# A change to a kernel

A Trainium2 kernel in raw Bass. Each change is traced through the code before it is run; then its result is given, and at the end why.

## The inputs

From the reference program:

~~~python
kernel_name = 'mk_sandwich_d2_jaxref_r8_3f8e07'
~~~

The reference program's inputs, by name, type and shape:

~~~text
L0_attn_x: float32 [1, 2048, 128]
L0_attn_w_qkv: float32 [384, 128]
L0_attn_w_proj: float32 [128, 128]
L0_attn_b_proj: float32 [128]
L0_ffn_gate_w: float32 [8, 128]
L0_ffn_expert_w: float32 [8, 128, 128]
L1_attn_Wq: float32 [128, 128]
L1_attn_bq: float32 [128]
L1_attn_Wk: float32 [128, 128]
L1_attn_bk: float32 [128]
L1_attn_Wv: float32 [128, 128]
L1_attn_bv: float32 [128]
L1_attn_Wo: float32 [128, 128]
L1_attn_bo: float32 [128]
L1_ffn_w_router: float32 [128, 8]
L1_ffn_w_gating: float32 [128, 8]
L1_ffn_w_gate: float32 [8, 128, 512]
L1_ffn_w_up: float32 [8, 128, 512]
L1_ffn_w_down: float32 [8, 512, 128]
~~~

## The kernel

This version passes the check below. Parts that the changes do not touch are left out, as marked.

~~~python
import concourse.bass as bass
from concourse import mybir
from contextlib import ExitStack
FP32 = mybir.dt.float32
BF16 = mybir.dt.bfloat16
ALU = mybir.AluOpType
ACT = mybir.ActivationFunctionType
AX = mybir.AxisListType
P = 128
N = 2048
NT = N // P
C = 512
NC = N // C
TC = C // P
H = 16
HD = P // H
SCALE = HD ** -0.5
NE = 8
# ... lines 19 to 23 left out
PARTS = 3
ROWS = PARTS * PARTS * HD
NAT_ROWS = 96
SHIFT_ROW = 96
T_ROWS = SHIFT_ROW + PARTS
class Chain:
    def __init__(self, sem):
        self.sem, self.n, self.turn, self.per, self.start = sem, 0, None, 0, 0
    def enter(self, turn, per):
        self.turn, self.per, self.start = turn, per, self.n
    def leave(self, turns):
        assert self.n - self.start == self.per, (self.n - self.start, self.per)
        self.n, self.turn = self.start + self.per * turns, None
    def value(self):
        return self.n if self.turn is None else self.turn * self.per + self.n
def sandwich(nc, x_in, w_qkv, w_proj, b_proj, gate_w, expert_w, Wq, bq, Wk, bk, Wv, bv, Wo, bo,
             w_router, w_gating, w_gate, w_up, w_down, out):
    ctx = ExitStack()
    with ctx:
        def sb(name, shape, dt=FP32):
            return ctx.enter_context(nc.sbuf_tensor(name, shape, dt))
        sems = {}
        def sem(name):
            if name not in sems:
                sems[name] = ctx.enter_context(nc.semaphore(name))
            return sems[name]
        X = sb("X", [P, NT, P])
        XN = sb("XN", [P, NT, P])
        XT = sb("XT", [P, N])
        ON = sb("ON", [P, NT, P])
        ident = sb("ident", [P, P])
        identb = sb("identb", [P, P], BF16)
        mask_nat = sb("mask_nat", [P, P], BF16)
        mask_t = sb("mask_t", [P, P], BF16)
        WT = sb("WT", [P, 16, P])
        gateT = sb("gateT", [P, NE])
        rgw = sb("rgw", [P, 2, NE])
        bias_bc = sb("bias_bc", [P, 3, P])
        bias_qk = sb("bias_qk", [P, 2])
        Wg = sb("Wg", [P, NE, F])
        Wu = sb("Wu", [P, NE, F])
# ... lines 65 to 82 stand in the diff
        expo = sb("expo", [P, NT, 2, NE])
        lred = sb("lred", [P, NT, 2])
        linv = sb("linv", [P, NT, 2])
        cw = sb("cw", [P, NT, NE])
        cwT = sb("cwT", [P, P])
        tie = sb("tie", [P, TC, NE])
        sc_max = sb("sc_max", [P, TC])
        sc_hit = sb("sc_hit", [P, TC, NE])
        onehot = sb("onehot", [P, TC, NE])
        A = sb("A", [P, 20480])
        V = A[:, 0:2048].rearrange("p (t h d) -> p t h d", t=NT, h=H)
        VH = [A[:, 2048 + 512 * s:2560 + 512 * s].rearrange("p (t d) -> p t d", t=NT)
              for s in range(2)]
        QS = [A[:, 8192 + 1024 * s:8192 + 1024 * (s + 1)].bitcast(BF16) for s in range(2)]
        KS = [A[:, 10240 + 1024 * s:10240 + 1024 * (s + 1)].bitcast(BF16) for s in range(2)]
        QP = A[:, 12288:15360].bitcast(BF16).rearrange("p (a n) -> p a n", a=PARTS)
        KP = A[:, 15360:18432].bitcast(BF16).rearrange("p (a n) -> p a n", a=PARTS)
        QF = [A[:, 18432 + C * i:18432 + C * (i + 1)] for i in range(2)]
        QR = [A[:, 19456 + C * i:19456 + C * (i + 1)] for i in range(2)]
# ... lines 102 to 105 left out
        HB = [A[:, 8192 + C * i:8192 + C * (i + 1)] for i in range(4)]
        SG = [A[:, 10240 + C * i:10240 + C * (i + 1)] for i in range(4)]
        XC = [A[:, 12288 + C * i:12288 + C * (i + 1)] for i in range(2)]
# ... lines 109 to 111 left out
        PS = ctx.enter_context(nc.psum_tensor("PS", [P, 8 * C], FP32))
        def bank(i, n=1):
            return PS[:, i * C:(i + n) * C]
        QD = [nc.dram_tensor(f"q_parts{l}", (PARTS, P, N), BF16, kind="Internal").ap() for l in range(2)]
        KD = [nc.dram_tensor(f"k_parts{l}", (PARTS, P, N), BF16, kind="Internal").ap() for l in range(2)]
        CD = nc.dram_tensor("cw_rows", (NE, N), FP32, kind="Internal").ap()
        link_sem = sem("dve_link")
        link_chain = Chain(link_sem)
        var_chain, std_chain = Chain(sem("var_ready")), Chain(sem("std_ready"))
        act_norms = [Chain(sem("var_ready")), Chain(sem("std_ready"))]
        def dve_link(dve, ins):
            link_chain.n += 1
            ins.then_inc(link_chain.sem, 1)
            dve.wait_ge(link_chain.sem, link_chain.value())
        def hold_wait():
            nc.vector.tensor_copy(held[:, 1:2], held[:, 0:1])
        def dve_norm(dve, src, ready=None):
            hold_wait()
            for t in range(TC):
                ins = nc.vector.bn_stats(stats[:, t, :], src(t))
            dve_link(dve, ins)
# ... lines 133 to 135 left out
            dve_link(dve, ins)
            var_chain.n += 1
            nc.vector.tensor_scalar(var_eps[:, :], mv[:, :, 1], LN_EPS, None, ALU.add).then_inc(var_chain.sem, 1)
            std_chain.n += 1
            dve.wait_ge(std_chain.sem, std_chain.value())
            dve_link(dve, nc.vector.reciprocal(rstd[:, :], std[:, :]))
        def dve_scale(dst, src, t):
            return nc.vector.tensor_scalar(dst, src, mv[:, t, 0:1], rstd[:, t:t + 1],
                                           ALU.subtract, ALU.mult)
        def act_std(act):
# ... lines 146 to 148 left out
            act.wait_ge(v.sem, v.value())
# ... lines 150 to 152 left out
        def chunk_of(buf, c):
            return buf[:, bass.ds(c * TC, TC), :]
        def cols(c, t=0, n=C):
            return bass.ds(c * C + t * P, n)
        def loop(eng, chains, per, turns=NC):
            class L:
                def __enter__(s):
                    s.f = eng.Fori(0, turns)
                    i = s.f.__enter__()
                    for ch, p in zip(chains, per):
                        ch.enter(i, p)
                    return i
                def __exit__(s, *a):
                    for ch in chains:
                        if a[0] is None:
# ... lines 168 to 179 stand in the diff
                    pieces = []
                    for k in range(k0, min(k0 + 2 * C, n), C):
                        w = min(C, n - k)
# ... lines 183 to 208 stand in the diff
            def steps(self, n):
                return self.g * (2 * STEPS[self.l]) + n
# ... lines 211 to 433 stand in the diff
                q = bass.AP(QD[l].tensor, head * (HD * N) + a * P * N, [[0, PARTS], [N, HD], [1, N]])
                k = bass.AP(KD[l].tensor, head * (HD * N), [[P * N, PARTS], [N, HD], [1, N]])
# ... lines 436 to 459 stand in the diff
                for t in range(TC):
                    ins = dve_scale(tile_of(XN, c, t), tile_of(X, c, t), t)
                ins.then_inc(sem(f"xn_ready{l}"), 1)
            with loop(dve, [link_chain], [6]) as c:
                for i, parts in ((0, QP), (1, KP)):
                    dve.wait_ge(sem(f"qk_biased{l}"), c * 2 + (i + 1))
                    p = [parts[:, a, cols(c)] for a in range(PARTS)]
                    dve_link(dve, nc.vector.tensor_copy(p[0], QF[i]))
                    dve_link(dve, nc.vector.tensor_tensor(QR[i], QF[i], p[0], ALU.subtract))
                    dve_link(dve, nc.vector.tensor_copy(p[1], QR[i]))
                    nc.vector.tensor_tensor(p[2], QR[i], p[1], ALU.subtract).then_inc(sem(f"parts_ready{l}"), 1)
                dve.wait_ge(sem(f"v_ready{l}"), c + 1)
                dst = V[:, bass.ds(c * TC, TC), :, 0:HD]
                src = bank(3).rearrange("p (t h d) -> p t h d", t=TC, h=H)
                if l == 0:
                    ins = nc.vector.tensor_copy(dst, src)
                else:
                    b = bias_bc[:, 1, :].rearrange("p (h d) -> p h d", h=H).unsqueeze(1).broadcast_to((P, TC, H, HD))
                    ins = nc.vector.tensor_tensor(dst, src, b, ALU.add)
                ins.then_inc(sem(f"v_taken{l}"), 1)
        def pe_transposes(src, b):
            for t in range(TC):
                ins = nc.tensor.transpose(PS[:, b * C + t * P:b * C + (t + 1) * P], src(t), ident[:, :])
            return ins
        def pe_front(pe, l):
            for c in range(NC):
# ... lines 486 to 489 left out
                for i, w in ((0, W_Q[l]), (1, W_K[l])):
                    pe.wait_ge(sem(f"qk_biased{l}"), c * 2)
                    nc.tensor.matmul(bank(1 + i), WT[:, w, :], XT[:, cols(c)], start=True, stop=True)\
                        .then_inc(sem(f"qk_ready{l}"), 1)
                pe.wait_ge(sem(f"v_taken{l}"), c)
                for t in range(TC):
                    ins = nc.tensor.matmul(PS[:, 3 * C + t * P:3 * C + (t + 1) * P], XT[:, cols(c, t, P)],
                                           WT[:, W_V[l], :], start=True, stop=True)
                ins.then_inc(sem(f"v_ready{l}"), 1)
        def act_front(act, l):
            with loop(act, act_norms, [1, 1]) as c:
                act_std(act)
            with act.Fori(0, NC) as c:
                act.wait_ge(sem(f"x_transposed{l}"), c + 1)
                nc.scalar.copy(XT[:, cols(c)], bank(0)).then_inc(sem(f"xt_ready{l}"), 1)
                for i in range(2):
                    act.wait_ge(sem(f"qk_ready{l}"), c * 2 + (i + 1))
                    act.wait_ge(sem(f"parts_ready{l}"), c * 2)
                    if l == 0:
                        ins = nc.scalar.copy(QF[i], bank(1 + i))
                    else:
                        ins = nc.scalar.activation(QF[i], bank(1 + i), ACT.Identity, bias=bias_qk[:, i:i + 1])
                    ins.then_inc(sem(f"qk_biased{l}"), 1)
        def sp_front(sp, l):
            with sp.Fori(0, NC) as c:
                for i, (parts, dst) in enumerate(((QP, QD[l]), (KP, KD[l]))):
                    sp.wait_ge(sem(f"parts_ready{l}"), c * 2 + (i + 1))
                    sp.dma_start(dst[:, :, cols(c)].rearrange("a p n -> p a n"), parts[:, :, cols(c)])\
                        .then_inc(sem(f"parts_stored{l}"), 16)
        def pe_project(pe, l):
            pe.wait_ge(asem(l, "o_used"), H * NC)
            for c in range(NC):
                pe.wait_ge(sem(f"ot_ready{l}"), c)
                pe_transposes(lambda t: tile_of(ON, c, t), 0).then_inc(sem(f"ot_transposed{l}"), 1)
                pe.wait_ge(sem(f"ot_ready{l}"), c + 1)
                pe.wait_ge(sem(f"y_taken{l}"), c)
                for t in range(TC):
                    ins = nc.tensor.matmul(PS[:, C + t * P:C + (t + 1) * P], XT[:, cols(c, t, P)],
                                           WT[:, W_O[l], :], start=True, stop=True)
                ins.then_inc(sem(f"y_ready{l}"), 1)
        def act_project(act, l):
            with loop(act, act_norms, [1, 1]) as c:
                act.wait_ge(sem(f"ot_transposed{l}"), c + 1)
                nc.scalar.copy(XT[:, cols(c)], bank(0)).then_inc(sem(f"ot_ready{l}"), 1)
                act_std(act)
        def dve_project(dve, l):
            bias = bias_bc[:, 0 if l == 0 else 2, :].unsqueeze(1).broadcast_to((P, TC, P))
            with loop(dve, [link_chain, var_chain, std_chain], [5, 1, 1]) as c:
                dve.wait_ge(sem(f"y_ready{l}"), c + 1)
                ins = nc.vector.tensor_tensor(chunk_of(XN, c), bank(1).rearrange("p (t n) -> p t n", t=TC), bias,
# ... lines 540 to 549 left out
        def dve_pick(dve):
# ... lines 551 to 555 left out
            with loop(dve, [link_chain, var_chain, std_chain], [4 + 2 * TC + 5, 1, 1]) as c:
# ... lines 557 to 567 left out
                for t in range(TC):
# ... lines 569 to 571 left out
                    nc.vector.tensor_tensor(picked, b, oh, ALU.mult).then_inc(sem("pick_taken"), 1)
# ... lines 573 to 599 left out
        def act_pick(act):
            with loop(act, act_norms, [1, 1]) as c:
                act_std(act)
            with loop(act, act_norms, [1, 1]) as c:
                act.wait_ge(sem("pick_transposed"), c + 1)
                nc.scalar.copy(XT[:, cols(c)], bank(0)).then_inc(sem("pick_xt"), 1)
                act_std(act)
        def dve_mix(dve):
# ... lines 608 to 617 left out
            nc.vector.tensor_tensor(logit[:, :, :, :], lg, bc(lred[:, :, :]), ALU.subtract).then_inc(sem("mix_shifted"), 1)
# ... lines 619 to 626 left out
            nc.vector.tensor_tensor(cw[:, :, :], cw[:, :, :], lred[:, :, 1].unsqueeze(2).broadcast_to((P, NT, NE)),
                                    ALU.mult).then_inc(sem("mix_cw"), 1)
# ... lines 629 to 636 left out
        def dve_mix_chunk(dve, cc, k):
            c = cc * 2 + k
            def weighted(e):
# ... lines 640 to 645 left out
                nc.vector.tensor_tensor(XC[e % 2], XT[:, cols(c)], CWB[k][:, e, :], ALU.mult).then_inc(sem("mix_xc"), 1)
            weighted(0)
            for i in range(32):
# ... lines 649 to 654 left out
                nc.vector.tensor_tensor(HB[i % 4], SG[i % 4], bank(4 + i % 2), ALU.mult).then_inc(sem("mix_h"), 1)
            dve.wait_ge(sem("mix_back"), c + 1)
            nc.vector.tensor_copy(chunk_of(XN, c), bank(0).rearrange("p (t n) -> p t n", t=TC)).then_inc(sem("mix_got"), 1)
# ... lines 658 to 662 left out
            nc.vector.tensor_tensor(chunk_of(X, c), chunk_of(X, c), chunk_of(XN, c), ALU.add).then_inc(sem("x_final"), 1)
        def act_mix(act):
            with loop(act, act_norms, [1, 1]) as c:
                act_std(act)
            with act.Fori(0, NC) as c:
                act.wait_ge(sem("mix_transposed"), c + 1)
                nc.scalar.copy(XT[:, cols(c)], bank(0)).then_inc(sem("mix_xt"), 1)
# ... lines 670 to 674 left out
            nc.scalar.copy(cwT[:, :], bank(0)[:, 0:P]).then_inc(sem("cw_rows"), 1)
            with loop(act, act_norms, [1, 1]) as c:
                for i in range(32):
# ... lines 678 to 680 left out
                    nc.scalar.activation(SG[i % 4], bank(2 + i % 2), ACT.Silu).then_inc(sem("mix_silu"), 1)
                act.wait_ge(sem("mix_down"), c * 32 + 32)
                nc.scalar.copy(o_sb[:, 0, :], bank(6)).then_inc(sem("mix_out"), 1)
                act_std(act)
        def pe_mix(pe):
            for c in range(NC):
# ... lines 687 to 690 left out
                for t in range(TC):
                    ins = nc.tensor.matmul(PS[:, bass.ds(c * (TC * 2 * NE) + (C + t * 2 * NE), 2 * NE)],
# ... lines 693 to 696 left out
            nc.tensor.transpose(bank(0)[:, 0:P], cw[:, :, :].rearrange("p t e -> p (t e)"), ident[:, :])\
                .then_inc(sem("cw_transposed"), 1)
            with pe.Fori(0, NC) as c:
                def down(i):
# ... lines 701 to 704 left out
                    nc.tensor.matmul(bank(6), Wd[:, i, :], HB[i % 4], start=i == 0, stop=i == 31)\
                        .then_inc(sem("mix_down"), 1)
                for i in range(32):
                    e, f = divmod(i, FB)
                    pe.wait_ge(sem("mix_silu"), c * 32 + (i - 1 if i >= 2 else 0))
                    nc.tensor.matmul(bank(2 + i % 2), Wg[:, e, f * P:(f + 1) * P], XT[:, cols(c)], start=True, stop=True)\
# ... lines 711 to 714 left out
                    nc.tensor.matmul(bank(4 + i % 2), Wu[:, e, f * P:(f + 1) * P], XC[e % 2], start=True, stop=True)\
# ... lines 716 to 722 left out
                pe_transposes(lambda t: o_sb[:, 0, t * P:(t + 1) * P], 0).then_inc(sem("mix_back"), 1)
        def sp_mix(sp):
            sp.wait_ge(sem("x_transposed1"), NC)
            sp.wait_ge(asem(1, "o_used"), H * NC)
            sp.dma_start(Wd[:, :, :], w_down.rearrange("e (f p) h -> p (e f) h", p=P)).then_inc(sem("wd_loaded"), 16)
            sp.wait_ge(sem("cw_rows"), 1)
            for t in range(NT):
                sp.dma_start(CD[:, t * P:(t + 1) * P], cwT[t * NE:(t + 1) * NE, :]).then_inc(sem("cw_stored"), 16)
            sp.wait_ge(sem("cw_stored"), NT * 16)
            out_v = out[0].rearrange("(t p) d -> p t d", p=P)
            def load(c):
                if c >= 2:
                    sp.wait_ge(sem("mix_xc"), 1 + (c - 1) * NE)
                src = bass.AP(CD.tensor, c * C, [[0, P], [N, NE], [1, C]])
                sp.dma_start(CWB[c % 2], src).then_inc(sem(f"cw_loaded{c % 2}"), 16)
            load(0)
            load(1)
            for c in range(NC):
# ... lines 741 to 743 left out
                sp.dma_start(out_v[:, c * TC:(c + 1) * TC, :], chunk_of(X, c)).then_inc(sem("stored"), 16)
# ... lines 745 to 748 left out
        def _(sp):
            sp.dma_start(X[:, :, :], x_in[0].rearrange("(t p) d -> p t d", p=P)).then_inc(sem("x_loaded"), 16)
# ... lines 751 to 755 left out
            for i, b in enumerate((b_proj, bv, bo)):
                sp.dma_start(bias_bc[:, i, :], b.partition_broadcast(P)).then_inc(sem("b_loaded"), 16)
            for i, b in enumerate((bq, bk)):
                sp.dma_start(bias_qk[:, i:i + 1], b.rearrange("(p a) -> p a", a=1)).then_inc(sem("b_loaded"), 16)
            for i, w in enumerate((w_router, w_gating)):
                sp.dma_start(rgw[:, i, :], w).then_inc(sem("b_loaded"), 16)
            sp.dma_start(Wg[:, :, :], w_gate.rearrange("e h f -> h e f")).then_inc(sem("wgu_loaded"), 16)
            sp.dma_start(Wu[:, :, :], w_up.rearrange("e h f -> h e f")).then_inc(sem("wgu_loaded"), 16)
            sp_front(sp, 0)
            sp_attention(sp, 0)
            sp_front(sp, 1)
            sp_attention(sp, 1)
            sp_mix(sp)
        @block.gpsimd
        def _(pool):
            nc.gpsimd.memset(ident[:, :], 0.0).then_inc(sem("zeroed"), 1)
# ... lines 772 to 778 stand in the diff
            nc.gpsimd.affine_select(out=mask_nat[:, :], in_=mask_nat[:, :], compare_op=ALU.is_ge, fill=MASKED, base=0,
                                    pattern=[[-1, P]], channel_multiplier=1).then_inc(sem("consts"), 1)
            nc.gpsimd.affine_select(out=mask_t[:, :], in_=mask_t[:, :], compare_op=ALU.is_ge, fill=MASKED, base=0,
                                    pattern=[[1, P]], channel_multiplier=-1).then_inc(sem("consts"), 1)
            for e in range(NE):
                nc.gpsimd.memset(tie[:, :, e], float(NE - e)).then_inc(sem("consts"), 1)
            for s in range(2):
                nc.gpsimd.memset(VH[s], 0.0).then_inc(sem("v_zeroed"), 1)
                pool.wait_ge(sem("v_zeroed"), s + 1)
                nc.gpsimd.memset(VH[s][:, :, HD], 1.0).then_inc(sem("pads"), 1)
                nc.gpsimd.memset(QS[s], 0.0).then_inc(sem("pads"), 1)
                nc.gpsimd.memset(KS[s], 0.0).then_inc(sem("ks_zeroed"), 1)
                pool.wait_ge(sem("ks_zeroed"), s + 1)
                nc.gpsimd.memset(KS[s][SHIFT_ROW:P, :], 1.0).then_inc(sem("ks_ones"), 1)
                pool.wait_ge(sem("ks_ones"), s + 1)
            nc.gpsimd.memset(probs_diag[:, :, :], 0.0).then_inc(sem("pads"), 1)
# ... lines 795 to 798 left out
        def _(act):
            for b in range(4):
                act.wait_ge(sem("w_transposed"), b + 1)
                nc.scalar.copy(WT[:, 4 * b:4 * b + 4, :].rearrange("p b c -> p (b c)"), bank(b + 1))\
                    .then_inc(sem("w_ready"), 1)
            act.wait_ge(sem("w_transposed"), 5)
            nc.scalar.copy(gateT[:, :], bank(5)[:, 0:NE]).then_inc(sem("w_ready"), 1)
# ... lines 806 to 808 left out
            act_attention(act, 0)
# ... lines 810 to 812 left out
            act_attention(act, 1)
# ... lines 814 to 816 left out
        def _(dve):
# ... lines 818 to 832 left out
        def _(pe):
            pe.wait_ge(sem("consts"), CONSTS)
            pe.wait_ge(sem("w_loaded"), 8 * 16)
            for b in range(4):
                for i in range(4):
                    ins = nc.tensor.transpose(PS[:, (b + 1) * C + i * P:(b + 1) * C + (i + 1) * P], raw[:, 4 * b + i, :],
                                              ident[:, :])
                ins.then_inc(sem("w_transposed"), 1)
            nc.tensor.transpose(bank(5)[:, 0:NE], raw_gate, ident[0:NE, 0:NE]).then_inc(sem("w_transposed"), 1)
# ... lines 842 to 856 left out
def kernel(**inputs):
# ... lines 858 to 862 left out
    for name in INS:
        a = np.ascontiguousarray(inputs[name])
        arrays[f"in_{name}"] = a
        args.append(nc.dram_tensor(f"in_{name}", a.shape, mybir.dt.from_np(a.dtype), kind="ExternalInput").ap())
# ... lines 867 to 870 left out
~~~

## The check

Each version is built for the chip and then run in the instruction-level simulator with its race detector on. The run must end, and the outputs must be finite and agree with the reference within bounds. A version can fail by a data race, a semaphore race, a deadlock, NaN or inf, wrong values, a read of memory that it has not written, or a refusal by the build. The simulator fills memory that was never written with NaN and refuses most reads of bytes that still belong to an earlier tile. The race detector takes semaphore waits and drains, with what follows from them, as order. Queue order serves between TensorE's matmuls and transposes, except in the row-tile case below; on another engine it does not order a compute instruction's write after an earlier compute instruction's read, whatever the distance. It also counts as data races, when nothing orders them, two engines on one PSUM bank and 32-partition quadrant, reads included; two matmuls from different row tiles of one tiling mode into one bank and quadrant; and two Pool instructions in which different Q7 cores both read or both write the same 16 partitions, the cores being counted from each operand's start partition. A wait on an engine's compute instruction covers its earlier compute instructions. Most reads of SBUF or PSUM bytes last written under another tensor's name are refused, padding included.

## Change 1, to the kernel above

~~~diff
--- before.py
+++ after.py
@@ -65,18 +65,19 @@
         probs = sb("probs", [P, 4, C])
         probs_diag = sb("probs_diag", [P, TC, C])
         o_sb = sb("o_sb", [P, 2, C])
-        max_row = sb("max_row", [P, 2, P], BF16)
+        max_row = sb("max_row", [P, 4, P], BF16)
         stats = sb("stats", [P, TC, 6])
         held = sb("held", [P, 2])
         mv = sb("mv", [P, TC, 2])
         var_eps = sb("var_eps", [P, TC])
         std = sb("std", [P, TC])
         rstd = sb("rstd", [P, TC])
-        mx = sb("mx", [P, 2, TC, 2])
+        mx = sb("mx", [P, 4, TC, 2])
+        neg = sb("neg", [P, 2, TC])
+        zeros = sb("zeros", [P, 2, TC])
         neg_max = sb("neg_max", [P, TC])
         rest1 = sb("rest1", [P, TC])
-        rest2 = sb("rest2", [P, TC])
-        max_parts = sb("max_parts", [P, 2, PARTS, TC], BF16)
+        max_parts = sb("max_parts", [P, 4, PARTS, TC], BF16)
         osum = sb("osum", [P, TC, HD + 1])
         oinv = sb("oinv", [P, TC])
         logit = sb("logit", [P, NT, 2, NE])
@@ -168,12 +169,18 @@
                             ch.leave(turns)
                     return s.f.__exit__(*a)
             return L()
-        def key_tiles(l, c):
-            return NT if l == 0 else TC * (c + 1)
-        ORDER = [[0, 1, 2, 3], [0, 3, 1, 2]]
-        LEAD = 2
-        def max_items(l, c):
-            items = []
+        ORDER = [[0, 1, 2, 3], [3, 2, 1, 0]]
+        LEAD = 3
+        TURN = 2 * NC
+        OPERANDS = 2 * PARTS * 16
+        def chunk(l, j):
+            return ORDER[l][j % NC]
+        def key_tiles(l, j):
+            return NT if l == 0 else TC * (chunk(l, j) + 1)
+        def steps_before(l, j):
+            return sum(key_tiles(l, u) for u in range(j))
+        def max_items(l, j):
+            items, c = [], chunk(l, j)
             for t in range(TC):
                 n = N if l == 0 else (TC * c + t + 1) * P
                 for s, k0 in enumerate(range(0, n, 2 * C)):
@@ -183,26 +190,24 @@
                         pieces.append((k, w, l == 1 and k + w == n))
                     items.append((t, s, pieces))
             return items
-        SLOTS = [[2, 2, 2, 2], [1, 1, 2, 2]]
-        STEPS = [sum(key_tiles(l, c) for c in range(NC)) for l in range(2)]
-        ITEMS = [sum(len(max_items(l, c)) for c in range(NC)) for l in range(2)]
-        def units(l, pair_first, pair_last):
-            order, res, step = ORDER[l], [], 0
-            item0 = [0]
-            for j in range(2 * NC + LEAD):
-                item0.append(item0[-1] + len(max_items(l, order[j % NC])))
-            for j in range(2 * NC):
-                c = order[j % NC]
-                v = j + LEAD
-                ahead = None if pair_last and v >= 2 * NC else (v // NC, order[v % NC], item0[v])
-                res.append((j, j // NC, c, step, ahead))
-                step += key_tiles(l, c)
-            return res
-        def o_pos(l, c, nitems):
-            at = 3
-            return at, sum(1 for k in range(nitems) if k * key_tiles(l, c) // max(nitems, 1) < at)
-        def m_pos(l, c):
-            return 8 if key_tiles(l, c) > 8 else key_tiles(l, c)
+        def items_before(l, j):
+            return sum(len(max_items(l, u)) for u in range(j))
+        def slots(l, j):
+            return 2 if l == 0 or chunk(l, j) >= 2 else 1
+        def ahead(l, j, last):
+            return [] if last and j + LEAD >= TURN else max_items(l, j + LEAD)
+        def items_at(l, j, n, i):
+            return [r for r in range(n) if r * key_tiles(l, j) // n == i]
+        def out_step(l, j):
+            return 3 if key_tiles(l, j) == TC else 5
+        def row_events(l, j, last):
+            ev = [[[(10, 2)]] * NC, [[(6, 1), (11, 2)], [(8, 2)], [(6, 2)], []]][l][j % NC]
+            return [(at, j + d) for at, d in ev if not (last and j + d >= TURN)]
+        def row_bank(l, v):
+            return 6 + (v % 2 if l == 1 and v % NC == 1 else (v + 1) % 2)
+        ROWS_AHEAD = [2, 1]
+        STEPS = [steps_before(l, NC) for l in range(2)]
+        ITEMS = [items_before(l, NC) for l in range(2)]
         class Turn:
             def __init__(self, l, g):
                 self.l, self.g = l, g
@@ -211,223 +216,224 @@
             def items(self, n):
                 return self.g * (2 * ITEMS[self.l]) + n
             def units(self, n):
-                return self.g * (2 * NC) + n
+                return self.g * TURN + n
+            def halves(self, n):
+                return self.g * (TURN // 2 * 16) + 16 * n
             def heads(self, n):
                 return self.g * 2 + n
-        def pairs(eng, l, body):
+        def turns(eng, l, body, chain=None, per=0):
             body(Turn(l, 0), True, False)
             with eng.Fori(1, H // 2 - 1) as g:
+                if chain:
+                    chain.n -= per
+                    chain.enter(g, per)
                 body(Turn(l, g), False, False)
+            if chain:
+                chain.leave(H // 2 - 1)
             body(Turn(l, H // 2 - 1), False, True)
         def asem(l, name):
             return sem(f"{name}{l}")
-        def pe_max_item(pe, l, T, s, c, r, item):
-            t, _, pieces = item
+        def slot(j):
+            return j // NC % 2
+        def pe_max_item(pe, l, T, v, r):
+            c = chunk(l, v)
+            t, _, pieces = max_items(l, v)[r]
+            r += items_before(l, v)
             if not (isinstance(T.g, int) and T.g == 0 and r < 2):
                 pe.wait_ge(asem(l, "max_taken"), T.items(r - 1))
             at = (r % 2) * 2
-            q = QS[s % 2][0:NAT_ROWS, c * C + t * P:c * C + (t + 1) * P]
+            q = QS[slot(v)][0:NAT_ROWS, c * C + t * P:c * C + (t + 1) * P]
             for n, (k, w, diag) in enumerate(pieces):
                 dst = PS[:, (at + n) * C:(at + n) * C + w]
-                ins = nc.tensor.matmul(dst, q, KS[s % 2][0:NAT_ROWS, k:k + w], start=True, stop=not diag)
+                ins = nc.tensor.matmul(dst, q, KS[slot(v)][0:NAT_ROWS, k:k + w], start=True, stop=not diag)
                 if diag:
                     ins = nc.tensor.matmul(dst[:, w - P:w], identb[:, :], mask_nat[:, :], start=False, stop=True)
             ins.then_inc(asem(l, "max_scores"), 1)
-        def pe_max_transpose(pe, l, T, v):
+        def row_psum(l, v):
+            return PS[0:PARTS * TC, row_bank(l, v) * C:row_bank(l, v) * C + P // 2].bitcast(BF16)
+        def pe_max_rows(pe, l, T, v):
             pe.wait_ge(asem(l, "max_parts_ready"), T.units(v + 1))
-            dst = PS[0:PARTS * TC, (6 + v % 2) * C:(6 + v % 2) * C + P // 2].bitcast(BF16)
-            nc.tensor.transpose(dst, max_parts[:, v % 2, :, :].rearrange("p a t -> p (a t)"),
+            nc.tensor.transpose(row_psum(l, v), max_parts[:, v % 4, :, :].rearrange("p a t -> p (a t)"),
                                 identb[:, :]).then_inc(asem(l, "max_rows"), 1)
+        def pe_transpose_out(pe, l, T, j):
+            pe.wait_ge(asem(l, "o_copied"), T.units(j + 1))
+            b = (6 + j % 2) * C
+            for t in range(TC):
+                ins = nc.tensor.transpose(PS[:, b + t * P:b + (t + 1) * P], o_sb[:, j % 2, t * P:(t + 1) * P],
+                                          ident[:, :])
+            ins.then_inc(asem(l, "o_transposed"), 1)
         def pe_attention(pe, l):
             pe.wait_ge(sem(f"v_taken{l}"), NC)
             pe.wait_ge(asem(l, "operands"), OPERANDS)
             T0 = Turn(l, 0)
-            r = 0
             for v in range(LEAD):
-                for item in max_items(l, ORDER[l][v]):
-                    pe_max_item(pe, l, T0, 0, ORDER[l][v], r, item)
-                    r += 1
-                if v == 0:
-                    pe_max_transpose(pe, l, T0, 0)
+                for r in range(len(max_items(l, v))):
+                    pe_max_item(pe, l, T0, v, r)
+                if v >= 1 and v - 1 < ROWS_AHEAD[l]:
+                    pe_max_rows(pe, l, T0, v - 1)
+            def weigh(j, i):
+                nk, c = key_tiles(l, j), chunk(l, j)
+                diag = l == 1 and i >= nk - TC
+                g = i % TC
+                q0 = P * g if diag and c > 0 else 0
+                src = probs_diag[:, g, q0:C] if diag else probs[:, (steps_before(l, j % TURN) + i) % 4, :]
+                b = (6 + j % 2) * C
+                nc.tensor.matmul(PS[32 * g:32 * g + 32, b + q0:b + C], VH[slot(j)][:, i, :], src,
+                                 start=i < TC, stop=i >= nk - TC, skip_group_check=True)\
+                    .then_inc(asem(l, "weighed"), 1)
             def body(T, first, last):
-                for j, s, c, step0, ahead in units(l, first, last):
-                    nk = key_tiles(l, c)
-                    items = max_items(l, ahead[1]) if ahead else []
-                    opos, _ = o_pos(l, c, len(items))
-                    mpos = m_pos(l, c)
-                    has_o = not (first and j == 0)
-                    has_m = not (last and j == 2 * NC - 1)
-                    ob = (6 + j % 2) * C
-                    r = 0
-                    def scores(i):
-                        n = step0 + i
+                behind = [] if first else [(TURN - 1, key_tiles(l, TURN - 1) - 2), (TURN - 1, key_tiles(l, TURN - 1) - 1)]
+                for j in range(TURN):
+                    nk, c, n0 = key_tiles(l, j), chunk(l, j), steps_before(l, j)
+                    items = ahead(l, j, last)
+                    rows = row_events(l, j, last)
+                    for i in range(nk):
+                        n = n0 + i
+                        if i == out_step(l, j) and not (first and j == 0):
+                            pe_transpose_out(pe, l, T, j - 1)
+                        for k, (at, v) in enumerate(rows):
+                            if i == at:
+                                if k:
+                                    pe.wait_ge(asem(l, "max_row_copied"), T.units(v))
+                                elif not (first and j == 0):
+                                    pe.wait_ge(asem(l, "o_used"), T.units(j))
+                                pe_max_rows(pe, l, T, v)
+                        if i == 0:
+                            pe.wait_ge(asem(l, f"max_shift{j % 2}_"), T.halves(j // 2 + 1))
                         if not (first and n < 2):
                             pe.wait_ge(asem(l, "exp_done"), T.steps(n - 1))
-                        if i == 0:
-                            pe.wait_ge(asem(l, "max_shift"), T.units(j + 1) * 48)
-                        q0 = P * (i - (nk - TC)) if l == 1 and i >= nk - TC else 0
+                        diag = l == 1 and i >= nk - TC
+                        q0 = P * (i % TC) if diag else 0
                         dst = PS[:, (4 + n % 2) * C + q0:(5 + n % 2) * C]
-                        diag = l == 1 and i >= nk - TC
-                        ins = nc.tensor.matmul(dst, KS[s][0:T_ROWS, i * P:(i + 1) * P],
-                                               QS[s][0:T_ROWS, c * C + q0:(c + 1) * C], start=True, stop=not diag)
+                        ins = nc.tensor.matmul(dst, KS[slot(j)][0:T_ROWS, i * P:(i + 1) * P],
+                                               QS[slot(j)][0:T_ROWS, c * C + q0:(c + 1) * C], start=True, stop=not diag)
                         if diag:
                             ins = nc.tensor.matmul(dst[:, 0:P], identb[:, :], mask_t[:, :], start=False, stop=True)
                         ins.then_inc(asem(l, "scores_t"), 1)
-                    def weigh(i):
-                        n = step0 + i
-                        pe.wait_ge(asem(l, "exp_done"), T.steps(n + 1))
-                        if i == 0 and not (first and j < 2):
-                            pe.wait_ge(asem(l, "o_used"), T.units(j - 1))
+                        for r in items_at(l, j, len(items), i) if items else []:
+                            if r == 0 and j % NC == NC - LEAD:
+                                pe.wait_ge(asem(l, "operands"), T.heads(slot(j) + 2) * OPERANDS)
+                            pe_max_item(pe, l, T, j + LEAD, r)
+                        if i == 2:
+                            if j % NC == 0:
+                                pe.wait_ge(asem(l, "values"), T.heads(slot(j) + 1))
+                            if not (first and j < 2):
+                                pe.wait_ge(asem(l, "o_used"), T.units(j - 1))
+                        behind.append((j, i))
+                        if n >= 2 or not first:
+                            weigh(*behind.pop(0))
+                if last:
+                    pe.wait_ge(asem(l, "exp_done"), H * STEPS[l])
+                    for u in behind:
+                        weigh(*u)
+            turns(pe, l, body)
+            pe_transpose_out(pe, l, Turn(l, H // 2 - 1), TURN - 1)
+        def act_out_copy(act, l, T, j):
+            act.wait_ge(asem(l, "weighed"), T.steps(steps_before(l, j + 1)))
+            nc.scalar.copy(o_sb[:, j % 2, :], bank(6 + j % 2)).then_inc(asem(l, "o_copied"), 1)
+        def act_max_rows(act, l, T, v):
+            act.wait_ge(asem(l, "max_rows"), T.units(v + 1))
+            nc.scalar.copy(max_row[0:PARTS * TC, v % 4, :], row_psum(l, v)).then_inc(asem(l, "max_row_copied"), 1)
+        def act_attention(act, l):
+            for v in range(ROWS_AHEAD[l]):
+                act_max_rows(act, l, Turn(l, 0), v)
+            def body(T, first, last):
+                for j in range(TURN):
+                    nk, n0 = key_tiles(l, j), steps_before(l, j)
+                    for i in range(nk):
+                        n = n0 + i
+                        if i == 3 and not (first and j == 0):
+                            act_out_copy(act, l, T, j - 1)
+                        for at, v in row_events(l, j, last):
+                            if i == at:
+                                act_max_rows(act, l, T, v)
+                        act.wait_ge(asem(l, "scores_t"), T.steps(n + 1))
                         diag = l == 1 and i >= nk - TC
-                        q0 = P * (i % TC) if diag and c > 0 else 0
-                        src = probs_diag[:, i % TC, q0:C] if diag else probs[:, n % 4, :]
-                        g = i % TC
-                        nc.tensor.matmul(PS[32 * g:32 * g + 32, ob + q0:ob + C], VH[s][:, i, :], src,
-                                         start=i < TC, stop=i >= nk - TC,
-                                         skip_group_check=True).then_inc(asem(l, "weighed"), 1)
-                    if j % NC == 0:
-                        pe.wait_ge(asem(l, "values"), T.heads(s + 1))
-                    if j % NC == NC - LEAD and ahead:
-                        pe.wait_ge(asem(l, "operands"), T.heads(s + 2) * OPERANDS)
-                    for i in range(nk + 2):
-                        if i == opos and has_o:
-                            pe.wait_ge(asem(l, "o_copied"), T.units(j))
-                            for t in range(TC):
-                                ins = nc.tensor.transpose(
-                                    PS[:, (6 + (j + 1) % 2) * C + t * P:(6 + (j + 1) % 2) * C + (t + 1) * P],
-                                    o_sb[:, (j + 1) % 2, t * P:(t + 1) * P], ident[:, :])
-                            ins.then_inc(asem(l, "o_transposed"), 1)
-                        if i == mpos and has_m:
-                            if has_o:
-                                pe.wait_ge(asem(l, "o_used"), T.units(j))
-                            pe_max_transpose(pe, l, T, j + 1)
-                        if i < nk:
-                            scores(i)
-                            while r < len(items) and r * nk // len(items) <= i:
-                                pe_max_item(pe, l, T, ahead[0], ahead[1], ahead[2] + r, items[r])
-                                r += 1
-                        if i >= 2:
-                            weigh(i - 2)
-            pairs(pe, l, body)
-            pe.wait_ge(asem(l, "o_copied"), H * NC)
-            for t in range(TC):
-                ins = nc.tensor.transpose(PS[:, 7 * C + t * P:7 * C + (t + 1) * P],
-                                          o_sb[:, 1, t * P:(t + 1) * P], ident[:, :])
-            ins.then_inc(asem(l, "o_transposed"), 1)
-        def act_o_copy(act, l, T, j):
-            n = sum(key_tiles(l, ORDER[l][u % NC]) for u in range(j + 1)) if j >= 0 else 0
-            act.wait_ge(asem(l, "weighed"), T.steps(n))
-            if not (isinstance(T.g, int) and T.g == 0 and j < 2):
-                act.wait_ge(asem(l, "o_used"), T.units(j - 1))
-            nc.scalar.copy(o_sb[:, j % 2, :], bank(6 + j % 2)).then_inc(asem(l, "o_copied"), 1)
-        def act_max_copy(act, l, T, v):
-            act.wait_ge(asem(l, "max_rows"), T.units(v + 1))
-            if not (isinstance(T.g, int) and T.g == 0 and v < 2):
-                act.wait_ge(asem(l, "max_shift"), T.units(v - 1) * 48)
-            src = PS[0:PARTS * TC, (6 + v % 2) * C:(6 + v % 2) * C + P // 2].bitcast(BF16)
-            nc.scalar.copy(max_row[0:PARTS * TC, v % 2, :], src).then_inc(asem(l, "max_row_copied"), 1)
-        def act_attention(act, l):
-            act_max_copy(act, l, Turn(l, 0), 0)
-            def body(T, first, last):
-                for j, s, c, step0, ahead in units(l, first, last):
-                    nk = key_tiles(l, c)
-                    for i in range(nk):
-                        n = step0 + i
-                        if i == 2 and not (first and j == 0):
-                            act_o_copy(act, l, T, j - 1)
-                        if i == m_pos(l, c) and not (last and j == 2 * NC - 1):
-                            act_max_copy(act, l, T, j + 1)
-                        diag = l == 1 and i >= nk - TC
-                        act.wait_ge(asem(l, "scores_t"), T.steps(n + 1))
-                        if diag:
-                            if not (first and j == 0):
-                                act.wait_ge(asem(l, "weighed"), T.steps(step0))
-                        elif not (first and n < 4):
-                            act.wait_ge(asem(l, "weighed"), T.steps(n - 3))
                         q0 = P * (i % TC) if diag else 0
                         dst = probs_diag[:, i % TC, q0:C] if diag else probs[:, n % 4, :]
                         nc.scalar.activation(dst, PS[:, (4 + n % 2) * C + q0:(5 + n % 2) * C], ACT.Exp,
                                              scale=SCALE).then_inc(asem(l, "exp_done"), 1)
-                    if nk == m_pos(l, c) and not (last and j == 2 * NC - 1):
-                        act_max_copy(act, l, T, j + 1)
-            pairs(act, l, body)
-            act_o_copy(act, l, Turn(l, H // 2 - 1), 2 * NC - 1)
-        def dve_max_chain(dve, l, T, v):
-            c = ORDER[l][v % NC]
-            dve_link(dve, nc.vector.tensor_reduce(neg_max[:, :], mx[:, v % 2, :, 0:SLOTS[l][c]], AX.X, ALU.max,
-                                                  negate=True))
-            if not (isinstance(T.g, int) and T.g == 0 and v < 2):
-                dve.wait_ge(asem(l, "max_rows"), T.units(v - 1))
-            m = max_parts[:, v % 2]
-            dve_link(dve, nc.vector.tensor_copy(m[:, 0, :], neg_max[:, :]))
-            dve_link(dve, nc.vector.tensor_tensor(rest1[:, :], neg_max[:, :], m[:, 0, :], ALU.subtract))
-            dve_link(dve, nc.vector.tensor_copy(m[:, 1, :], rest1[:, :]))
-            nc.vector.tensor_tensor(m[:, 2, :], rest1[:, :], m[:, 1, :], ALU.subtract)\
-                .then_inc(asem(l, "max_parts_ready"), 1)
-        MAX_LINKS = 4
-        def dve_reduce(dve, l, T, v, r, item):
-            t, slot, pieces = item
+            turns(act, l, body)
+            act_out_copy(act, l, Turn(l, H // 2 - 1), TURN - 1)
+        def dve_reduce(dve, l, T, v, r):
+            t, s, pieces = max_items(l, v)[r]
+            r += items_before(l, v)
             w = pieces[-1][0] + pieces[-1][1] - pieces[0][0]
             dve.wait_ge(asem(l, "max_scores"), T.items(r + 1))
             at = (r % 2) * 2 * C
-            return nc.vector.tensor_reduce(mx[:, v % 2, t, slot:slot + 1], PS[:, at:at + w], AX.X, ALU.max)\
+            nc.vector.tensor_reduce(mx[:, v % 4, t, s:s + 1], PS[:, at:at + w], AX.X, ALU.max)\
                 .then_inc(asem(l, "max_taken"), 1)
-        def dve_output(dve, l, T, j, s, c):
-            dve.wait_ge(asem(l, "o_transposed"), T.units(j + 1))
-            if not (isinstance(T.g, int) and T.g == 0 and j == 0):
-                dve.wait_ge(asem(l, "o_used"), T.units(j))
-            src = bank(6 + j % 2).rearrange("p (t g d) -> p t d g", t=TC, g=4)
-            dve_link(dve, nc.vector.tensor_reduce(osum[:, :, :], src[:, :, 0:HD + 1, :], AX.X, ALU.add))
-            dve_link(dve, nc.vector.reciprocal(oinv[:, :], osum[:, :, HD]))
-            dst = ON[:, c * TC:(c + 1) * TC, bass.ds(T.heads(s) * HD, HD)]
-            nc.vector.tensor_tensor(dst, osum[:, :, 0:HD], oinv[:, :].unsqueeze(2).broadcast_to((P, TC, HD)),
-                                    ALU.mult).then_inc(asem(l, "o_used"), 1)
-        OUT_LINKS = 2
+        def dve_output(dve, l, T, j):
+            def total():
+                dve.wait_ge(asem(l, "o_transposed"), T.units(j + 1))
+                src = bank(6 + j % 2).rearrange("p (t g d) -> p t d g", t=TC, g=4)
+                nc.vector.tensor_reduce(osum[:, :, :], src[:, :, 0:HD + 1, :], AX.X, ALU.add)\
+                    .then_inc(asem(l, "o_summed"), 1)
+            def inverse():
+                dve.wait_ge(asem(l, "o_summed"), T.units(j + 1))
+                nc.vector.reciprocal(oinv[:, :], osum[:, :, HD]).then_inc(asem(l, "o_inverse"), 1)
+            def divide():
+                dve.wait_ge(asem(l, "o_inverse"), T.units(j + 1))
+                c = chunk(l, j)
+                dst = ON[:, c * TC:(c + 1) * TC, bass.ds(T.heads(slot(j) if j >= 0 else -1) * HD, HD)]
+                nc.vector.tensor_tensor(dst, osum[:, :, 0:HD], oinv[:, :].unsqueeze(2).broadcast_to((P, TC, HD)),
+                                        ALU.mult).then_inc(asem(l, "o_used"), 1)
+            return [total, inverse, divide]
         def dve_attention(dve, l):
             T0 = Turn(l, 0)
-            r = 0
             for v in range(LEAD):
-                for item in max_items(l, ORDER[l][v]):
-                    dve_reduce(dve, l, T0, v, r, item)
-                    r += 1
-                dve.wait_ge(asem(l, "max_taken"), r)
-                dve_max_chain(dve, l, T0, v)
+                for r in range(len(max_items(l, v))):
+                    dve_reduce(dve, l, T0, v, r)
             def body(T, first, last):
-                for j, s, c, step0, ahead in units(l, first, last):
-                    items = max_items(l, ahead[1]) if ahead else []
-                    _, before = o_pos(l, c, len(items))
-                    pj = j - 1
-                    for n in range(len(items) + 1):
-                        if n == before and not (first and j == 0):
-                            dve_output(dve, l, T, pj, pj // NC if pj >= 0 else -1, ORDER[l][pj % NC])
-                        if n < len(items):
-                            dve_reduce(dve, l, T, j + LEAD, ahead[2] + n, items[n])
-                    if ahead:
-                        dve.wait_ge(asem(l, "max_taken"), T.items(ahead[2] + len(items)))
-                        dve_max_chain(dve, l, T, j + LEAD)
-            per = 2 * NC * (MAX_LINKS + OUT_LINKS)
-            body(Turn(l, 0), True, False)
-            turns = H // 2 - 2
-            with dve.Fori(1, H // 2 - 1) as g:
-                base = link_chain.n
-                link_chain.n -= per
-                link_chain.enter(g, per)
-                body(Turn(l, g), False, False)
-            link_chain.leave(turns + 1)
-            assert link_chain.n == base + per * turns
-            body(Turn(l, H // 2 - 1), False, True)
-            dve_output(dve, l, Turn(l, H // 2 - 1), 2 * NC - 1, 1, ORDER[l][NC - 1])
+                for j in range(TURN):
+                    items = ahead(l, j, last)
+                    before = sum(len(items_at(l, j, len(items), i)) for i in range(out_step(l, j))) if items else 0
+                    out_ops = [] if first and j == 0 else dve_output(dve, l, T, j - 1)
+                    for r in range(len(items)):
+                        if r >= before and out_ops:
+                            out_ops.pop(0)()
+                        dve_reduce(dve, l, T, j + LEAD, r)
+                    for op in out_ops:
+                        op()
+            turns(dve, l, body)
+            dve.wait_ge(asem(l, "o_used"), H * NC - 1)
+            for op in dve_output(dve, l, Turn(l, H // 2 - 1), TURN - 1):
+                op()
+        pool_chain = Chain(sem("pool_link"))
+        def pool_link(pool, ins):
+            pool_chain.n += 1
+            ins.then_inc(pool_chain.sem, 1)
+            pool.wait_ge(pool_chain.sem, pool_chain.value())
+        def pool_max_parts(pool, l, T, v):
+            tt = nc.gpsimd.tensor_tensor
+            pool.wait_ge(asem(l, "max_taken"), T.items(items_before(l, v + 1)))
+            n = slots(l, v)
+            pool_link(pool, tt(neg[:, 0:n, :], zeros[:, 0:n, :], mx[:, v % 4, :, 0:n].rearrange("p t s -> p s t"),
+                               ALU.subtract))
+            pool_link(pool, tt(neg_max[:, :], neg[:, 0, :], neg[:, n - 1, :], ALU.min))
+            m = max_parts[:, v % 4]
+            pool_link(pool, tt(m[:, 0, :], neg_max[:, :], neg_max[:, :], ALU.max))
+            pool_link(pool, tt(rest1[:, :], neg_max[:, :], m[:, 0, :], ALU.subtract))
+            pool_link(pool, tt(m[:, 1, :], rest1[:, :], rest1[:, :], ALU.max))
+            tt(m[:, 2, :], rest1[:, :], m[:, 1, :], ALU.subtract).then_inc(asem(l, "max_parts_ready"), 1)
+        PART_LINKS = 5
         def pool_attention(pool, l):
             pool.wait_ge(sem(f"v_taken{l}"), NC)
-            def values(T, s, free):
-                if free:
-                    pool.wait_ge(asem(l, "weighed"), T.steps((s - 1) * STEPS[l]))
-                nc.gpsimd.tensor_copy(VH[s % 2][:, :, 0:HD], V[:, :, T.heads(s), :]).then_inc(asem(l, "values"), 1)
+            def values(T, head):
+                nc.gpsimd.tensor_copy(VH[head % 2][:, :, 0:HD], V[:, :, T.heads(head), :]).then_inc(asem(l, "values"), 1)
+            T0 = Turn(l, 0)
+            values(T0, 0)
+            for v in range(LEAD):
+                pool_max_parts(pool, l, T0, v)
             def body(T, first, last):
-                for s in range(2):
-                    values(T, s, not first)
-            pairs(pool, l, body)
-        OPERANDS = 2 * PARTS * 16
+                for j in range(TURN):
+                    if j % NC == 1 and not (last and slot(j) == 1):
+                        if not (first and slot(j) == 0):
+                            pool.wait_ge(asem(l, "weighed"), T.steps(slot(j) * STEPS[l]))
+                        values(T, slot(j) + 1)
+                    if ahead(l, j, last):
+                        pool_max_parts(pool, l, T, j + LEAD)
+            turns(pool, l, body, pool_chain, TURN * PART_LINKS)
         def sp_operands(sp, l, head, s):
             for a in range(PARTS):
                 rows = slice(a * PARTS * HD, (a + 1) * PARTS * HD)
@@ -436,24 +442,24 @@
                 sp.dma_start(QS[s][rows, :], q).then_inc(asem(l, "operands"), 16)
                 sp.dma_start(KS[s][rows, :], k).then_inc(asem(l, "operands"), 16)
         def sp_max_rows(sp, l, T, v):
-            c, s = ORDER[l][v % NC], (v // NC) % 2
+            c = chunk(l, v)
             sp.wait_ge(asem(l, "max_row_copied"), T.units(v + 1))
-            for a in range(PARTS):
-                dst = QS[s][SHIFT_ROW + a:SHIFT_ROW + a + 1, c * C:(c + 1) * C].rearrange("p (t n) -> p t n", t=TC)
-                sp.dma_start(dst, max_row[a * TC:(a + 1) * TC, v % 2, :]).then_inc(asem(l, "max_shift"), 16)
+            dst = QS[slot(v)][SHIFT_ROW:SHIFT_ROW + PARTS, c * C:(c + 1) * C].rearrange("p (t n) -> p t n", t=TC)
+            sp.dma_start(dst, max_row[0:PARTS * TC, v % 4, :]).then_inc(asem(l, f"max_shift{v % 2}_"), 16)
         def sp_attention(sp, l):
             sp.wait_ge(sem(f"parts_stored{l}"), 2 * NC * 16)
             sp_operands(sp, l, 0, 0)
-            sp_max_rows(sp, l, Turn(l, 0), 0)
+            for v in range(ROWS_AHEAD[l]):
+                sp_max_rows(sp, l, Turn(l, 0), v)
             def body(T, first, last):
-                for j, s, c, step0, ahead in units(l, first, last):
-                    if j % NC == 0 and not (last and s == 1):
-                        if not (first and s == 0):
-                            sp.wait_ge(asem(l, "weighed"), T.steps(s * STEPS[l]))
-                        sp_operands(sp, l, T.heads(s + 1), (s + 1) % 2)
-                    if not (last and j == 2 * NC - 1):
-                        sp_max_rows(sp, l, T, j + 1)
-            pairs(sp, l, body)
+                for j in range(TURN):
+                    if j % NC == 0 and not (last and slot(j) == 1):
+                        if not (first and slot(j) == 0):
+                            sp.wait_ge(asem(l, "weighed"), T.steps(slot(j) * STEPS[l]))
+                        sp_operands(sp, l, T.heads(slot(j) + 1), (slot(j) + 1) % 2)
+                    for _, v in row_events(l, j, last):
+                        sp_max_rows(sp, l, T, v)
+            turns(sp, l, body)
         def dve_front(dve, l):
             with loop(dve, [link_chain, var_chain, std_chain], [3, 1, 1]) as c:
                 dve_norm(dve, lambda t: tile_of(X, c, t))
@@ -772,7 +778,8 @@
             nc.gpsimd.memset(identb[:, :], 0.0).then_inc(sem("zeroed"), 1)
             nc.gpsimd.memset(mask_nat[:, :], 0.0).then_inc(sem("zeroed"), 1)
             nc.gpsimd.memset(mask_t[:, :], 0.0).then_inc(sem("zeroed"), 1)
-            pool.wait_ge(sem("zeroed"), 4)
+            nc.gpsimd.memset(zeros[:, :, :], 0.0).then_inc(sem("zeroed"), 1)
+            pool.wait_ge(sem("zeroed"), 5)
             for m in (ident, identb):
                 nc.gpsimd.affine_select(out=m[:, :], in_=m[:, :], compare_op=ALU.not_equal, fill=1.0, base=0,
                                         pattern=[[-1, P]], channel_multiplier=1).then_inc(sem("consts"), 1)
~~~

### Trace

1. Hunks in order.
   - Buffers: `max_row`, `mx` and `max_parts` get 4 slots; `neg` and `zeros` are new, `rest2` goes.
   - Schedule helpers: `ORDER[1]` becomes `[3, 2, 1, 0]`, `LEAD` 3; `items_at`, `out_step`, `row_events` and `row_bank` are new.
   - `Turn.halves`, and `turns` replaces `pairs` with an optional chain.
   - PE: weighing is deferred through `behind`; row transposes go to banks 6/7.
   - ACT: the `weighed` waits before exp and the `o_used` and `max_shift` waits go.
   - DVE: the output is three ops on `o_summed`, `o_inverse`, `o_used`, interleaved with the reduces.
   - Pool: the max parts move here, on `pool_link`.
   - SP: one DMA per row set, on `max_shift0_`/`max_shift1_`.
   - Pool constants: `zeros` is memset, and the `zeroed` wait is 5.

2. Are exp writes to `probs` still ordered without the `weighed` wait? At step n PE issues scores n, then weigh n-2. ACT waits `scores_t` n+1, which covers weigh n-3 and so weigh n-4, the last reader of slot n%4. In layer 1, chunk 1's diagonal steps 4..7 precede chunk 0's 0..3 at distance 4, so `probs_diag` has the same cover. Weigh n-2 reads after `exp_done` n-1, which includes exp n-2. The turn lengths of 128 and 80 steps keep n%4 and n%2 aligned. `behind` carries exactly two entries across each turn.

3. Do row transposes collide with outputs in layer 0? At unit j, i=10, v=j+2 lies in bank 6+(j+1)%2, the bank of output j-1, after `o_used` `T.units(j)`. ACT's row copy precedes exp 10, and PE waits for later exps before weighing unit j+1 there. In the prologue v=0 uses bank 7 and v=1 bank 6; both copies precede exp 0, which PE awaits before its first weigh at n=2. No collision.

4. Pool's new ops: all operands are SBUF, as the GPSIMD rule requires. `zeros` is memset before its use in the Pool stream, and the wait at 5 covers it. Before slot v%4 of `mx` is rewritten for v=j+3, PE has waited `max_parts_ready` for v up to j+1 in unit j-1, and DVE follows PE by `max_scores`. `neg`, `neg_max` and `rest1` are protected by links. Chain count: prologue 15, each of the first seven turns 40; `leave(7)` gives 15+280=295, which agrees with 15+40+6*40.

5. SP: dst is 3 partitions of 4x128, src 12 partitions of 128, in the same (a t) n order, 1536 elements each. Each parity semaphore has one DMA in flight: v=2 is issued only after PE has passed unit 0's wait on `max_shift0_`. `T.halves` is 64 per turn, which is four DMAs of 16.

6. DVE output: can `total` overwrite `osum` while the previous `divide` reads it? In unit j, PE waits `o_used` `T.units(j - 1)` at i=2 before the transposes at i=3 or 5, and `total` waits `o_transposed`. The earlier divide is ordered by that.

7. The waits now form a loop PE to DVE to PE: PE's row step waits for `o_used`, while DVE places reduces between the three output ops. Does the row step ever precede an item that DVE needs? Layer 0: nk=16 and 8 items, at i = 0,2,4,6,8,10,12,14. `before` counts i<5, so 3. DVE does total, reduce 3 (i=6), inverse, reduce 4 (i=8), divide. The row step is i=10, and both items are issued by then. Layer 0 proceeds. In its last turn, units 5 and on have no items and run all output ops at once.

8. Layer 1, first turn, j=0: `row_events` gives (6, v=1) and (11, v=2). The first skips `o_used` because of `elif not (first and j == 0)`; the second waits `max_row_copied` 2, which ACT supplies at its own i=6. This unit runs.

9. Layer 1, j=1: chunk 2, nk=12. Items are for v=4, chunk 3: n is 1664 to 2048, two items per t, 8 in all. `r * 12 // 8` gives 0,1,3,4,6,7,9,10, so `before` is 4. Divide follows reduces 4 and 5, whose items are at i=6 and 7. The row step is i=8, so this unit also runs.

10. Layer 1, j=2: chunk 1, nk=8, `out_step` 5. Items are for v=5, chunk 2: n is 1152, 1280, 1408, 1536, two items each, 8 in all. `r * 8 // 8` puts item r at i=r, and `before` is 5. The DVE stream comes from
   `if r >= before and out_ops: out_ops.pop(0)()` followed by `dve_reduce(...)`:
   - r=5: total, reduce 5;
   - r=6: inverse, reduce 6;
   - r=7: divide, reduce 7.
   PE at i=5 issues the output transposes, scores 5 and item 5. At i=6, `row_events` has `(6, 2)`, so with k=0 PE reaches `pe.wait_ge(asem(l, "o_used"), T.units(j))`, a wait for 2. Output 0 gave 1; output 1's divide must give the second. That divide stands behind reduce 6, which has `dve.wait_ge(asem(l, "max_scores"), T.items(r + 1))` for item 6. PE issues item 6 only later in i=6, after the row wait and the scores.

11. Can anything else break the cycle? `o_used` is incremented only by `divide`, and `max_scores` only by `pe_max_item`, whose call lies after the blocked wait in PE's in-order stream. DVE is strict FIFO, so divide cannot pass reduce 6. PE waits for DVE and DVE for PE, on every schedule.

12. The same shape appears at layer 1, j=4: nk=16, items for v=7, chunk 0, at i=0,4,8,12; `before` is 2. Divide follows reduces 2 and 3 (i=8 and 12), but the row step at i=6 waits `o_used` 4. That would also block, though j=2 is met first.

13. Weighing: layer 0's orderings, buffers, banks and counts closed in steps 2 to 7, so no earlier race or bad read was found. The cycle of step 10 does not depend on timing and comes in layer 1's first turn. The forecast is a deadlock, with PE held on `o_used1` and DVE on `max_scores1`.

Verdict before the run: it deadlocks (chance of passing: 3 in 100).

### Result

The version was refused by the build.

~~~text
AssertionError: tensor_tensor on nc.gpsimd: min with in0 dt.float32, in1 dt.float32 and out dt.float32 has no Pool-engine datapath: with a floating-point out the Pool engine runs only pow, or add, subtract and mult on floating-point inputs (neuron-cc: NCC_IBIR766 "the Pool engine only supports pow/add/subtract/mult for float TensorTensor", or NCC_IXCG966 / NCC_IXCG083 when in0 is a 32- or 64-bit integer); use nc.vector.tensor_tensor
  line 775, in sandwich: @block.gpsimd
  line 803, in _: pool_attention(pool, 0)
  line 427, in pool_attention: pool_max_parts(pool, l, T0, v)
  line 413, in pool_max_parts: pool_link(pool, tt(neg_max[:, :], neg[:, 0, :], neg[:, n - 1, :], ALU.min))
~~~

## Trying a fix

The message says that Pool has no datapath for a float `ALU.min`: with a float output, `tensor_tensor` there runs only pow, add, subtract and mult. `pool_max_parts`, which the change moved to Pool, breaks this three times: the `min` of two `neg` slots, and two `ALU.max` operations that only round `neg_max` and `rest1` to BF16. The build stops at the first. A repair can use a legal rounding and take a true maximum elsewhere. Adding `zeros` rounds on Pool; DVE can take the negated maximum as the kernel did before, into four slots under a semaphore. The splitting stays on Pool, with three links per unit. Behind the refusal waits the cycle of steps 10 and 12. The row step needs only bank 6 or 7 read out, which `total` signals through `o_summed`, ahead of the reduces that hold `divide`.

~~~diff
--- before.py
+++ after.py
@@ -74,7 +74,6 @@
         rstd = sb("rstd", [P, TC])
         mx = sb("mx", [P, 4, TC, 2])
-        neg = sb("neg", [P, 2, TC])
         zeros = sb("zeros", [P, 2, TC])
-        neg_max = sb("neg_max", [P, TC])
+        neg_max = sb("neg_max", [P, 4, TC])
         rest1 = sb("rest1", [P, TC])
         max_parts = sb("max_parts", [P, 4, PARTS, TC], BF16)
@@ -297,5 +296,5 @@
                                     pe.wait_ge(asem(l, "max_row_copied"), T.units(v))
                                 elif not (first and j == 0):
-                                    pe.wait_ge(asem(l, "o_used"), T.units(j))
+                                    pe.wait_ge(asem(l, "o_summed"), T.units(j))
                                 pe_max_rows(pe, l, T, v)
                         if i == 0:
@@ -380,4 +379,8 @@
                                         ALU.mult).then_inc(asem(l, "o_used"), 1)
             return [total, inverse, divide]
+        def dve_negate(dve, l, T, v):
+            dve.wait_ge(asem(l, "max_taken"), T.items(items_before(l, v + 1)))
+            nc.vector.tensor_reduce(neg_max[:, v % 4, :], mx[:, v % 4, :, 0:slots(l, v)], AX.X, ALU.max,
+                                    negate=True).then_inc(asem(l, "max_negated"), 1)
         def dve_attention(dve, l):
             T0 = Turn(l, 0)
@@ -385,4 +388,5 @@
                 for r in range(len(max_items(l, v))):
                     dve_reduce(dve, l, T0, v, r)
+                dve_negate(dve, l, T0, v)
             def body(T, first, last):
                 for j in range(TURN):
@@ -396,4 +400,6 @@
                     for op in out_ops:
                         op()
+                    if items:
+                        dve_negate(dve, l, T, j + LEAD)
             turns(dve, l, body)
             dve.wait_ge(asem(l, "o_used"), H * NC - 1)
@@ -407,15 +413,11 @@
         def pool_max_parts(pool, l, T, v):
             tt = nc.gpsimd.tensor_tensor
-            pool.wait_ge(asem(l, "max_taken"), T.items(items_before(l, v + 1)))
-            n = slots(l, v)
-            pool_link(pool, tt(neg[:, 0:n, :], zeros[:, 0:n, :], mx[:, v % 4, :, 0:n].rearrange("p t s -> p s t"),
-                               ALU.subtract))
-            pool_link(pool, tt(neg_max[:, :], neg[:, 0, :], neg[:, n - 1, :], ALU.min))
+            pool.wait_ge(asem(l, "max_negated"), T.units(v + 1))
             m = max_parts[:, v % 4]
-            pool_link(pool, tt(m[:, 0, :], neg_max[:, :], neg_max[:, :], ALU.max))
-            pool_link(pool, tt(rest1[:, :], neg_max[:, :], m[:, 0, :], ALU.subtract))
-            pool_link(pool, tt(m[:, 1, :], rest1[:, :], rest1[:, :], ALU.max))
+            pool_link(pool, tt(m[:, 0, :], neg_max[:, v % 4, :], zeros[:, 0, :], ALU.add))
+            pool_link(pool, tt(rest1[:, :], neg_max[:, v % 4, :], m[:, 0, :], ALU.subtract))
+            pool_link(pool, tt(m[:, 1, :], rest1[:, :], zeros[:, 0, :], ALU.add))
             tt(m[:, 2, :], rest1[:, :], m[:, 1, :], ALU.subtract).then_inc(asem(l, "max_parts_ready"), 1)
-        PART_LINKS = 5
+        PART_LINKS = 3
         def pool_attention(pool, l):
             pool.wait_ge(sem(f"v_taken{l}"), NC)
~~~

Pool now runs only add and subtract on floats. Its chain counts 9 in the prologue and 24 per turn. Slots of `mx` and `neg_max` are reused only after `max_negated`, `max_parts_ready` and `max_scores` have linked the engines. At layer 1, j=2, `total` precedes reduce 5, so the row step at i=6 is released; j=4 likewise. The remaining risk is a race in the many dropped waits, or a refusal in the ACT, DVE or PE streams not yet built. Chance of passing: 72 in 100.

The patched version passed the check.

The pass bears out the operator fault. The row-step edit was not run apart, so the deadlock stays a reading of the code; nothing ran on a chip. The patch cures the refusal and gives up part of the change: the negated maximum returns to DVE. "24 per turn" holds for the first seven turns; the last adds 15. "only add and subtract on floats" holds for `tensor_tensor`; Pool also copies `V`.

## Why change 1 failed

The rule comes from the message: whether Pool's `tensor_tensor` can run a call depends on the operator together with its input and output dtypes. The `ALU.subtract` on fp32 tiles before the refused call is allowed. Before the change `dve_max_chain` did this arithmetic on DVE, with a negated `tensor_reduce` and `tensor_copy` for rounding, so Pool's limit never applied. The build stops at that call, so no wait or schedule is involved.

On a chip. The build refuses this version, so no program exists and nothing reaches a chip.

The trace in hindsight. Step 4 went wrong. It passed the new Pool operations with "all operands are SBUF, as the GPSIMD rule requires", checking memory, waits and link counts but never the operator. `ALU.min` and two `ALU.max` stand in plain sight on floating-point tiles, so the question of whether Pool has each operator should have stayed open. Step 13's forecast falls with it: the build stops before any wait can block. Its narrower statement, that no earlier race or bad read was found, is not tested by the refusal.

Step 4 also has a slip that changes nothing: in layer 1 `row_events` is empty at `j % NC == 3`, so for the unit after it PE has waited `max_parts_ready` only for v up to j, in unit j-2. Slot v%4 of `mx` needs only v=j-1, so it is still covered.

The cycle in steps 10 to 12 recounts correctly, but it was not run. The patched version lacks it: PE's row step waits for `o_summed`, which `total` raises. At layer 1, `j=2`, `total` precedes reduce 5 and needs only items up to 4 and the transposes at step 5. At `j=4` it precedes reduce 2, so the row step at 6 no longer depends on the items at steps 8 and 12.

To carry over. When a change moves arithmetic to Pool, check each call's operator together with its input and output dtypes, besides memory, waits and counts. In this case floating-point `min` and `max` were refused or refusable while `add` and `subtract` were allowed.
